# First full kernel: a two-layer transformer-conv GNN as dense masked attention, with a one-hot edge-count mask, hand-placed semaphores on five engines, and a residual layer norm

A Trainium2 kernel in raw Bass, reviewed for correctness before it was run.

## The reference

~~~python
import numpy as np
import jax
import jax.numpy as jnp
def _softmax(x, axis=-1):
    return jax.nn.softmax(x, axis=axis)
def _gelu(x):
    return jax.nn.gelu(x, approximate=True)
def _silu(x):
    return jax.nn.silu(x)
def _sigmoid(x):
    return jax.nn.sigmoid(x)
def _layernorm(x, axis=-1, eps=1e-05):
    m = jnp.mean(x, axis=axis, keepdims=True)
    v = jnp.var(x, axis=axis, keepdims=True)
    return (x - m) / jnp.sqrt(v + eps)
def _scatter_add(tgt, idx, src, axis=0):
    return tgt.at[idx].add(src)
def _segment_sum(src, seg, n):
    return jax.ops.segment_sum(src, seg, n)
kernel_name = 'mk_gnn_resnorm_d1_gnn_r16_6e1e0a'
def setup_inputs(seed: int=0):
    np.random.seed(seed)
    _w = jnp.asarray
    def _rec_inputs():
        import jax
        import jax.numpy as jnp
        _gk = jax.random.key(seed)
        x = -0.0008691 + 1 * jax.random.normal(jax.random.fold_in(_gk, 1), (3125, 128), jnp.float32)
        _s = jax.random.randint(jax.random.fold_in(_gk, 2), (50000,), 0, 3125, jnp.int32)
        _d = jax.random.randint(jax.random.fold_in(_gk, 3), (50000,), 0, 3125, jnp.int32)
        _loop = jnp.arange(3125, dtype=jnp.int32)
        src = jnp.concatenate([_s, _d, _loop])
        dst = jnp.concatenate([_d, _s, _loop])
        _o = jnp.argsort(dst, stable=True)
        src = src[_o]
        dst = dst[_o]
        return (x, src, dst)
    x, src, dst = _rec_inputs()
    def _L0_gnn_setup():
        import jax, jax.numpy as jnp
        import numpy as np
        N = 625
        E = 10000
        IN = 128
        H1, C1 = (4, 128)
        H2, C2 = (2, 128)
        def transformer_conv(x, src, dst, Wq, bq, Wk, bk, Wv, bv, Ws, bs, H, C, concat):
            n = x.shape[0]
            q = (x @ Wq + bq).reshape(n, H, C)
            k = (x @ Wk + bk).reshape(n, H, C)
            v = (x @ Wv + bv).reshape(n, H, C)
            alpha = jnp.einsum('ehc,ehc->eh', q[dst], k[src]) / jnp.sqrt(jnp.float32(C))
            amax = jax.ops.segment_max(alpha, dst, num_segments=n)
            amax = jax.lax.stop_gradient(jnp.where(jnp.isfinite(amax), amax, 0.0))
            p = jnp.exp(alpha - amax[dst])
            denom = jax.ops.segment_sum(p, dst, num_segments=n) + 1e-16
            out = jax.ops.segment_sum(p[:, :, None] * v[src], dst, num_segments=n)
            out = out / denom[:, :, None]
            out = out.reshape(n, H * C) if concat else out.mean(axis=1)
            return out + x @ Ws + bs
        key = jax.random.key(seed)
        ks = jax.random.split(key, 20)
        w = lambda k, s: jax.random.normal(k, s, jnp.float32) * 0.02
        inp = {'x': jax.random.normal(ks[0], (N, IN), jnp.float32), 'edge_index': jax.random.randint(ks[1], (2, E), 0, N, jnp.int32), 'Wq1': w(ks[2], (IN, H1 * C1)), 'bq1': w(ks[3], (H1 * C1,)), 'Wk1': w(ks[4], (IN, H1 * C1)), 'bk1': w(ks[5], (H1 * C1,)), 'Wv1': w(ks[6], (IN, H1 * C1)), 'bv1': w(ks[7], (H1 * C1,)), 'Ws1': w(ks[8], (IN, H1 * C1)), 'bs1': w(ks[9], (H1 * C1,)), 'Wq2': w(ks[10], (H1 * C1, H2 * C2)), 'bq2': w(ks[11], (H2 * C2,)), 'Wk2': w(ks[12], (H1 * C1, H2 * C2)), 'bk2': w(ks[13], (H2 * C2,)), 'Wv2': w(ks[14], (H1 * C1, H2 * C2)), 'bv2': w(ks[15], (H2 * C2,)), 'Ws2': w(ks[16], (H1 * C1, C2)), 'bs2': w(ks[17], (C2,))}
        return inp
    _L0_gnn_all = _L0_gnn_setup()
    _L0_gnn_in = {k: v for k, v in _L0_gnn_all.items() if k in ('Wq1', 'bq1', 'Wk1', 'bk1', 'Wv1', 'bv1', 'Ws1', 'bs1', 'Wq2', 'bq2', 'Wk2', 'bk2', 'Wv2', 'bv2', 'Ws2', 'bs2')}
    del _L0_gnn_all
    return {'x': x, 'src': src, 'dst': dst, 'L0_gnn_Wq1': _L0_gnn_in['Wq1'], 'L0_gnn_bq1': _L0_gnn_in['bq1'], 'L0_gnn_Wk1': _L0_gnn_in['Wk1'], 'L0_gnn_bk1': _L0_gnn_in['bk1'], 'L0_gnn_Wv1': _L0_gnn_in['Wv1'], 'L0_gnn_bv1': _L0_gnn_in['bv1'], 'L0_gnn_Ws1': _L0_gnn_in['Ws1'], 'L0_gnn_bs1': _L0_gnn_in['bs1'], 'L0_gnn_Wq2': _L0_gnn_in['Wq2'], 'L0_gnn_bq2': _L0_gnn_in['bq2'], 'L0_gnn_Wk2': _L0_gnn_in['Wk2'], 'L0_gnn_bk2': _L0_gnn_in['bk2'], 'L0_gnn_Wv2': _L0_gnn_in['Wv2'], 'L0_gnn_bv2': _L0_gnn_in['bv2'], 'L0_gnn_Ws2': _L0_gnn_in['Ws2'], 'L0_gnn_bs2': _L0_gnn_in['bs2']}
def reference(x, src, dst, L0_gnn_Wq1, L0_gnn_bq1, L0_gnn_Wk1, L0_gnn_bk1, L0_gnn_Wv1, L0_gnn_bv1, L0_gnn_Ws1, L0_gnn_bs1, L0_gnn_Wq2, L0_gnn_bq2, L0_gnn_Wk2, L0_gnn_bk2, L0_gnn_Wv2, L0_gnn_bv2, L0_gnn_Ws2, L0_gnn_bs2):
    import jax
    import jax.numpy as jnp
    def _L0_gnn_ref(x, edge_index, Wq1, bq1, Wk1, bk1, Wv1, bv1, Ws1, bs1, Wq2, bq2, Wk2, bk2, Wv2, bv2, Ws2, bs2):
        import jax, jax.numpy as jnp
        import numpy as np
        N = 625
        E = 10000
        IN = 128
        H1, C1 = (4, 128)
        H2, C2 = (2, 128)
        def transformer_conv(x, src, dst, Wq, bq, Wk, bk, Wv, bv, Ws, bs, H, C, concat):
            n = x.shape[0]
            q = (x @ Wq + bq).reshape(n, H, C)
            k = (x @ Wk + bk).reshape(n, H, C)
            v = (x @ Wv + bv).reshape(n, H, C)
            alpha = jnp.einsum('ehc,ehc->eh', q[dst], k[src]) / jnp.sqrt(jnp.float32(C))
            amax = jax.ops.segment_max(alpha, dst, num_segments=n)
            amax = jax.lax.stop_gradient(jnp.where(jnp.isfinite(amax), amax, 0.0))
            p = jnp.exp(alpha - amax[dst])
            denom = jax.ops.segment_sum(p, dst, num_segments=n) + 1e-16
            out = jax.ops.segment_sum(p[:, :, None] * v[src], dst, num_segments=n)
            out = out / denom[:, :, None]
            out = out.reshape(n, H * C) if concat else out.mean(axis=1)
            return out + x @ Ws + bs
        src, dst = (edge_index[0], edge_index[1])
        h = transformer_conv(x, src, dst, Wq1, bq1, Wk1, bk1, Wv1, bv1, Ws1, bs1, H1, C1, True)
        h = jax.nn.relu(h)
        out = transformer_conv(h, src, dst, Wq2, bq2, Wk2, bk2, Wv2, bv2, Ws2, bs2, H2, C2, False)
        return out
    edge_index = jnp.stack([src, dst])
    x = _layernorm(x + _L0_gnn_ref(x, edge_index, L0_gnn_Wq1, L0_gnn_bq1, L0_gnn_Wk1, L0_gnn_bk1, L0_gnn_Wv1, L0_gnn_bv1, L0_gnn_Ws1, L0_gnn_bs1, L0_gnn_Wq2, L0_gnn_bq2, L0_gnn_Wk2, L0_gnn_bk2, L0_gnn_Wv2, L0_gnn_bv2, L0_gnn_Ws2, L0_gnn_bs2), axis=-1)
    return x
_drawn_inputs = setup_inputs
def setup_inputs(seed=0):
    import zlib
    import numpy as np
    out = dict(_drawn_inputs(seed))
    spreads = {}
    factors = {'L0_gnn_Wq1': 8.0,
     'L0_gnn_bq1': 8.0,
     'L0_gnn_Wk1': 8.0,
     'L0_gnn_bk1': 64.0,
     'L0_gnn_Wv1': 4.489,
     'L0_gnn_bv1': 7.583,
     'L0_gnn_bs1': 8.0,
     'L0_gnn_Wq2': 8.0,
     'L0_gnn_bq2': 40.597,
     'L0_gnn_Wk2': 8.0,
     'L0_gnn_bk2': 64.0,
     'L0_gnn_bv2': 4.539,
     'L0_gnn_bs2': 2.871}
    for name, (base, spread) in spreads.items():
        noise = np.random.default_rng([zlib.crc32(name.encode()), seed]).standard_normal(out[name].shape)
        drawn = base * np.exp(spread * noise) if base else spread * noise
        out[name] = jnp.asarray(drawn.astype(out[name].dtype))
    for name, factor in factors.items():
        out[name] = (out[name] * factor).astype(out[name].dtype)
    return out
~~~

## The kernel

A first version; none has passed the check yet.

The kernel turns the sorted edge list into a dense log-multiplicity mask. For each window of 125 destinations it multiplies one-hot matrices on TensorE and takes `Ln(2*count + tiny)`, with a large negative value where no edge exists. Both graph-attention layers then run as dense attention over all 3125 sources, software-pipelined by one head so that scores of the next head overlap the probability-value product of the current one. Layer 1's activations go through DRAM in transposed form. Layer 2 averages its heads, adds skip and residual, and is normalised at the end.

~~~python
from contextlib import ExitStack
import concourse.bass as bass
import concourse.mybir as mybir
F32 = mybir.dt.float32
F16 = mybir.dt.float16
BF16 = mybir.dt.bfloat16
I32 = mybir.dt.int32
ALU = mybir.AluOpType
ACT = mybir.ActivationFunctionType
AX = mybir.AxisListType
RMAX = bass.bass_isa.ReduceOp.max
N = 3125
TP = 125
NT = N // TP
C = 128
H1, H2 = 4, 2
E = 103125
CE = 125
NCH = E // CE
CG = 11
CP = NCH // CG
PT = 4
PW = PT * TP
PIECES = [(a, min(a + PW, N)) for a in range(0, N, PW)]
NP = len(PIECES)
MID = N // 2
PAD = -3.0 * N
SCALE = float(C) ** -0.5
TINY = 2.0 ** -60
NEG_SLOPE = 1e30
NO_EDGE = 1e28
EPS_DENOM = 1e-16
EPS_NORM = 1e-5
def wait(eng, sem, value):
    if not (isinstance(value, int) and value <= 0):
        eng.wait_ge(sem, value)
def tiles_of(p):
    return range(PIECES[p][0] // TP, PIECES[p][1] // TP)
def build(nc, x, src, dst, Wq1, bq1, Wk1, bk1, Wv1, bv1, Ws1, bs1,
          Wq2, bq2, Wk2, bk2, Wv2, bv2, Ws2, bs2, out):
    mask_dram = nc.dram_tensor("mask_scratch", (NT, TP, N), F32, kind="Internal").ap()
    hT_dram = nc.dram_tensor("hT_scratch", (NT, C, H1 * TP), F32, kind="Internal").ap()
    with ExitStack() as ctx:
        def sb(name, shape, dt=F32):
            return ctx.enter_context(nc.sbuf_tensor(name, shape, dt))
        ident = sb("ident", [C, C])
        xres = sb("xres", [TP, NT, C])
        with ExitStack() as lay:
            def sb1(name, shape, dt=F32):
                return lay.enter_context(nc.sbuf_tensor(name, shape, dt))
            layer1 = {
                "featT": sb1("xT", [C, NT, 1, TP]),
                "KT": sb1("KT1", [C, H1, N]),
                "V": sb1("V1", [TP, NT, H1 * C]),
                "Wq": sb1("Wq1_sb", [C, 1, H1 * C]),
                "Ws": sb1("Ws1_sb", [C, 1, H1 * C]),
                "bq": sb1("bq1_sb", [C, H1]),
                "bs": sb1("bs1_sb", [TP, H1 * C]),
            }
            mask_and_projections(nc, x, src, dst, Wk1, bk1, Wv1, bv1, Wq1, bq1, Ws1, bs1, bs2,
                                 ident, xres, layer1, mask_dram)
            attention(nc, 1, H1, 1, layer1, mask_dram, ident, hT_dram=hT_dram)
        with ExitStack() as lay:
            def sb2(name, shape, dt=F32):
                return lay.enter_context(nc.sbuf_tensor(name, shape, dt))
            layer2 = {
                "featT": sb2("hT", [C, NT, H1, TP]),
                "KT": sb2("KT2", [C, H2, N]),
                "V": sb2("V2", [TP, NT, H2 * C]),
                "Wq": sb2("Wq2_sb", [C, H1, H2 * C]),
                "Ws": sb2("Ws2_sb", [C, H1, C]),
                "bq": sb2("bq2_sb", [C, H2]),
            }
            y = sb2("y", [TP, NT, C])
            stats = sb2("stats", [TP, NT, 6])
            projections2(nc, Wk2, bk2, Wv2, bv2, Wq2, bq2, Ws2, layer2, hT_dram)
            attention(nc, 2, H2, H1, layer2, mask_dram, ident, xres=xres, y=y, stats=stats)
            layer_norm(nc, y, stats, out)
def mask_and_projections(nc, x, src, dst, Wk, bk, Wv, bv, Wq, bq, Ws, bs, bs2,
                         ident, xres, L, mask_dram):
    xT, KT, V = L["featT"], L["KT"], L["V"]
    with ExitStack() as ctx:
        def sb(name, shape, dt=F32):
            return ctx.enter_context(nc.sbuf_tensor(name, shape, dt))
        def sem(name):
            return ctx.enter_context(nc.semaphore(name))
        Wk_sb, Wv_sb = sb("Wk1_sb", [C, H1 * C]), sb("Wv1_sb", [C, H1 * C])
        bk_sb, bv_sb = sb("bk1_sb", [C, H1]), sb("bv1_sb", [TP, H1 * C])
        bs2_sb = sb("bs2_sb", [TP, C])
        ends_i = sb("ends_i", [CP, 2, CG * CE], I32)
        ends_f = sb("ends_f", [CP, 2, CG * CE])
        dstE, srcE = sb("dstE", [CE, NCH + 1]), sb("srcE", [CE, NCH + 1])
        nodes = sb("nodes", [CE, N], F16)
        dst_hot = sb("dst_hot", [CE, 2, TP], BF16)
        src_hot = sb("src_hot", [CE, 2, N], BF16)
        zeros = sb("zeros", [CE, TP], BF16)
        log_sb = sb("log_sb", [TP, N])
        neg_sb = sb("neg_sb", [TP, 2, PW])
        tiny = sb("tiny", [TP, 1])
        win = sb("win", [CP, NT, CG])
        chunk_id = sb("chunk_id", [CP, CG])
        dmin, dmax = sb("dmin", [CP, CG]), sb("dmax", [CP, CG])
        below, touch, cand = (sb(n, [CP, NT, CG]) for n in ("below", "touch", "cand"))
        span, span_all = sb("span", [CP, 2, NT]), sb("span_all", [CP, 2, NT])
        first_c, steps_f, ends_cum, zero_row = (sb(n, [1, NT]) for n in ("first_c", "steps_f", "ends_cum", "zero_row"))
        end_c = sb("end_c", [1, NT])
        steps_i = sb("steps_i", [1, NT], I32)
        starts_f, offs_f = sb("starts_f", [1, NT]), sb("offs_f", [1, NT])
        table = sb("table", [1, 3, NT], I32)
        bank = [ctx.enter_context(nc.psum_tensor(f"mask_bank{i}", [C, 512], F32)) for i in range(8)]
        s_ends = [sem("dst_loaded"), sem("src_loaded")]
        s_x, s_wk, s_wv, s_bias, s_late = (sem(n) for n in ("x_loaded", "wk_loaded", "wv_loaded", "bias_loaded", "late_loaded"))
        s_ident0, s_ident, s_const = sem("ident_zeroed"), sem("ident_ready"), sem("const_ready")
        s_dve = sem("dve_chain")
        s_xtp, s_xt = sem("xT_in_psum"), sem("xT_ready")
        s_kp, s_k = sem("key_in_psum"), sem("key_ready")
        s_vp, s_v = sem("value_in_psum"), sem("value_ready")
        s_ep, s_e = sem("ends_in_psum"), sem("ends_ready")
        s_span, s_all = sem("span_ready"), sem("span_reduced")
        s_table = sem("table_ready")
        s_hot, s_hot_free = sem("hot_ready"), sem("hot_free")
        s_cnt, s_cnt_free = sem("count_ready"), sem("count_free")
        s_neg = sem("negative_ready")
        s_masked, s_stored = sem("mask_ready"), sem("mask_stored")
        def ends_in(eng, which, dram):
            eng.dma_start(ends_i[:, which, :], dram.rearrange("(p n) -> p n", p=CP)).then_inc(s_ends[which], 16)
        XG = 4
        x_groups = [range(a, min(a + XG, NT)) for a in range(0, NT, XG)]
        EG = 6
        e_groups = [(w, g, min(g + EG, CG)) for w in range(2) for g in range(0, CG, EG)]
        KB, VB, EB = (0, 1), (2, 3), (4, 5)
        with nc.Block() as block:
            @block.sync
            def _(sp):
                ends_in(sp, 0, dst)
                sp.dma_start(xres[:, :, :], x.rearrange("(t p) c -> p t c", p=TP)).then_inc(s_x, 16)
                ends_in(sp, 1, src)
                with sp.Fori(0, NT) as w:
                    sp.wait_ge(s_masked, (w + 1) * NP)
                    sp.dma_start(mask_dram[bass.ds(w, 1)].rearrange("a p n -> (a p) n"), log_sb[:, :]).then_inc(s_stored, 16)
                sp.wait_ge(s_stored, 16 * NT)
            @block.scalar
            def _(act):
                act.dma_start(Wk_sb[:, :], Wk).then_inc(s_wk, 16)
                act.dma_start(Wv_sb[:, :], Wv).then_inc(s_wv, 16)
                with nc.allow_non_contiguous_dma("small bias columns"):
                    act.dma_start(bk_sb[:, :], bk.rearrange("(h c) -> c h", c=C)).then_inc(s_bias, 16)
                    act.dma_start(L["bq"][:, :], bq.rearrange("(h c) -> c h", c=C)).then_inc(s_late, 16)
                act.dma_start(bv_sb[:, :], bv.partition_broadcast(TP)).then_inc(s_bias, 16)
                act.dma_start(bs2_sb[:, :], bs2.partition_broadcast(TP)).then_inc(s_bias, 16)
                act.dma_start(L["bs"][:, :], bs.partition_broadcast(TP)).then_inc(s_late, 16)
                act.dma_start(L["Wq"][:, 0, :], Wq).then_inc(s_late, 16)
                act.dma_start(L["Ws"][:, 0, :], Ws).then_inc(s_late, 16)
                for n, g in enumerate(x_groups):
                    act.wait_ge(s_xtp, n + 1)
                    act.copy(xT[:, g[0]:g[-1] + 1, 0, :].rearrange("c t n -> c (t n)"),
                             bank[EB[n % 2]][:, 0:len(g) * TP]).then_inc(s_xt, 1)
                act.wait_ge(s_bias, 48)
                for n in range(H1 * NP):
                    h, (a, b) = n // NP, PIECES[n % NP]
                    act.wait_ge(s_kp, n + 1)
                    act.activation(KT[:, h, a:b], bank[KB[n % 2]][:, 0:b - a], ACT.Identity,
                                   bias=bk_sb[:, h:h + 1]).then_inc(s_k, 1)
                act.wait_ge(s_late, 64)
                act.wait_ge(s_const, 3)
                with act.Fori(0, NT) as w:
                    act.wait_ge(s_stored, 16 * w)
                    for p, (a, b) in enumerate(PIECES):
                        act.wait_ge(s_cnt, NP * w + p + 1)
                        act.activation(log_sb[:, a:b], bank[p][0:TP, 0:b - a], ACT.Ln,
                                       bias=tiny[:, 0:1], scale=2.0).then_inc(s_cnt_free, 1)
            @block.gpsimd
            def _(pool):
                pool.memset(ident[:, :], 0.0).then_inc(s_ident0, 1)
                pool.wait_ge(s_ident0, 1)
                pool.affine_select(out=ident[:, :], in_=ident[:, :], compare_op=ALU.not_equal, fill=1.0, base=0,
                                   pattern=[[-1, C]], channel_multiplier=1).then_inc(s_ident, 1)
                pool.iota(win[:, :, :], [[TP, NT], [0, CG]], base=0, channel_multiplier=0,
                          allow_small_or_imprecise_dtypes=True).then_inc(s_const, 1)
                pool.iota(chunk_id[:, :], [[1, CG]], base=0, channel_multiplier=CG,
                          allow_small_or_imprecise_dtypes=True).then_inc(s_const, 1)
                pool.memset(tiny[:, :], TINY).then_inc(s_const, 1)
                pool.iota(nodes[:, :], [[1, N]], base=-MID, channel_multiplier=0,
                          allow_small_or_imprecise_dtypes=True).then_inc(s_const, 1)
                pool.wait_ge(s_span, 2)
                pool.partition_all_reduce(span_all[:, :, :].rearrange("p a t -> p (a t)"),
                                          span[:, :, :].rearrange("p a t -> p (a t)"), CP, RMAX).then_inc(s_all, 1)
                pool.wait_ge(s_bias, 48)
                pool.wait_ge(s_xtp, len(x_groups))
                pool.tensor_tensor(xres[:, :, :], xres[:, :, :],
                                   bs2_sb[:, :].unsqueeze(1).broadcast_to([TP, NT, C]), ALU.add).then_inc(s_const, 1)
                with pool.Fori(0, NT) as w:
                    for p, (a, b) in enumerate(PIECES):
                        pool.wait_ge(s_cnt_free, NP * (w + 1) + p + 1)
                        pool.tensor_scalar(neg_sb[:, p % 2, 0:b - a], log_sb[:, a:b], 0.0, NEG_SLOPE, ALU.min,
                                           ALU.mult).then_inc(s_neg, 1)
                        pool.wait_ge(s_neg, NP * w + p + 1)
                        pool.tensor_tensor(log_sb[:, a:b], log_sb[:, a:b], neg_sb[:, p % 2, 0:b - a],
                                           ALU.add).then_inc(s_masked, 1)
            @block.vector
            def _(dve):
                chain = [0]
                def link(ins):
                    chain[0] += 1
                    ins.then_inc(s_dve, 1)
                    dve.wait_ge(s_dve, chain[0])
                dve.memset(zeros[:, :], 0.0).then_inc(s_hot_free, 2)
                dve.memset(zero_row[:, :], 0.0).then_inc(s_cnt_free, NP)
                dve.memset(dstE[:, NCH:NCH + 1], PAD)
                dve.memset(srcE[:, NCH:NCH + 1], PAD)
                for which in range(2):
                    dve.wait_ge(s_ends[which], 16)
                    link(dve.tensor_copy(ends_f[:, which, :], ends_i[:, which, :]))
                    if which == 0:
                        d = ends_f[:, 0, :].rearrange("p (g e) -> p g e", g=CG)
                        dve.tensor_reduce(dmin[:, :], d, AX.X, ALU.min)
                        link(dve.tensor_reduce(dmax[:, :], d, AX.X, ALU.max))
                dve.wait_ge(s_const, 2)
                lo = dmin[:, :].unsqueeze(1).broadcast_to([CP, NT, CG])
                hi = dmax[:, :].unsqueeze(1).broadcast_to([CP, NT, CG])
                ids = chunk_id[:, :].unsqueeze(1).broadcast_to([CP, NT, CG])
                link(dve.tensor_tensor(below[:, :, :], lo, win[:, :, :], ALU.subtract))
                link(dve.tensor_scalar(below[:, :, :], below[:, :, :], float(TP), None, ALU.is_lt))
                link(dve.tensor_tensor(touch[:, :, :], hi, win[:, :, :], ALU.subtract))
                link(dve.scalar_tensor_tensor(touch[:, :, :], touch[:, :, :], 0.0, below[:, :, :], ALU.is_ge, ALU.mult))
                link(dve.scalar_tensor_tensor(cand[:, :, :], ids, -float(NCH), touch[:, :, :], ALU.add, ALU.mult))
                dve.tensor_reduce(span[:, 0, :], cand[:, :, :], AX.X, ALU.min, negate=True).then_inc(s_span, 1)
                link(dve.scalar_tensor_tensor(below[:, :, :], ids, 1.0, touch[:, :, :], ALU.add, ALU.mult))
                dve.tensor_reduce(span[:, 1, :], below[:, :, :], AX.X, ALU.max).then_inc(s_span, 1)
                for n, (which, g0, g1) in enumerate(e_groups):
                    dve.wait_ge(s_ep, n + 1)
                    to = (dstE, srcE)[which][:, 0:NCH].rearrange("e (p g) -> e g p", g=CG)[:, g0:g1, :]
                    dve.tensor_scalar(to, bank[6 + n % 2][0:CE, 0:(g1 - g0) * CP].rearrange("e (g p) -> e g p", p=CP),
                                      -float(MID), None, ALU.add).then_inc(s_e, 1)
                dve.wait_ge(s_all, 1)
                link(dve.tensor_scalar(first_c[:, :], span_all[0:1, 0, :], -1.0, float(NCH), ALU.mult, ALU.add))
                link(dve.tensor_scalar(first_c[:, :], first_c[:, :], float(NCH - 1), None, ALU.min))
                link(dve.tensor_tensor(end_c[:, :], span_all[0:1, 1, :], first_c[:, :], ALU.subtract))
                link(dve.tensor_scalar(end_c[:, :], end_c[:, :], 1.0, 1.0, ALU.max, ALU.add))
                link(dve.tensor_copy(steps_i[:, :], end_c[:, :]))
                link(dve.tensor_scalar(steps_i[:, :], steps_i[:, :], 1, None, ALU.arith_shift_right))
                link(dve.tensor_copy(steps_f[:, :], steps_i[:, :]))
                link(dve.tensor_tensor_scan(ends_cum[:, :], steps_f[:, :], zero_row[:, :], 0.0, ALU.add, ALU.add))
                link(dve.tensor_tensor(starts_f[:, :], ends_cum[:, :], steps_f[:, :], ALU.subtract))
                link(dve.scalar_tensor_tensor(offs_f[:, :], starts_f[:, :], -2.0, first_c[:, :], ALU.mult, ALU.add))
                dve.tensor_copy(table[:, 0, :], starts_f[:, :]).then_inc(s_table, 1)
                dve.tensor_copy(table[:, 1, :], ends_cum[:, :]).then_inc(s_table, 1)
                dve.tensor_copy(table[:, 2, :], offs_f[:, :]).then_inc(s_table, 1)
                dve.wait_ge(s_bias, 48)
                for t in range(NT):
                    dve.wait_ge(s_vp, t + 1)
                    dve.tensor_tensor(V[:, t, :], bank[VB[t % 2]][0:TP, :], bv_sb[:, :], ALU.add).then_inc(s_v, 1)
                dve.wait_ge(s_const, 4)
                dve.wait_ge(s_e, len(e_groups))
                dve.wait_ge(s_table, 3)
                with dve.Fori(0, NT) as w:
                    j0 = dve.value_load(table[0:1, 0, bass.ds(w, 1)], min_val=0, max_val=NCH * NT)
                    j1 = dve.value_load(table[0:1, 1, bass.ds(w, 1)], min_val=1, max_val=NCH * NT)
                    off = dve.value_load(table[0:1, 2, bass.ds(w, 1)], min_val=-2 * NCH * NT, max_val=NCH)
                    with dve.Fori(j0, j1) as j:
                        for u in range(2):
                            c = nc.s_assert_within(2 * j + off + u, 0, NCH, skip_runtime_bounds_check_because=
                                                   "the table's chunks end at NCH, the pad column")
                            dve.wait_ge(s_hot_free, 2 * j + u + 1)
                            dve.tensor_scalar(dst_hot[:, u, :], nodes[:, bass.ds(w * TP, TP)], dstE[:, bass.ds(c, 1)],
                                              None, ALU.is_equal)
                            dve.tensor_scalar(src_hot[:, u, :], nodes[:, :], srcE[:, bass.ds(c, 1)],
                                              None, ALU.is_equal).then_inc(s_hot, 1)
            @block.tensor
            def _(pe):
                pe.wait_ge(s_ident, 1)
                for n, (which, g0, g1) in enumerate(e_groups):
                    pe.wait_ge(s_dve, 1 if which == 0 else 3)
                    wait(pe, s_e, n - 1)
                    for g in range(g0, g1):
                        last = pe.transpose(bank[6 + n % 2][0:CE, (g - g0) * CP:(g - g0 + 1) * CP],
                                            ends_f[:, which, g * CE:(g + 1) * CE], ident[0:CP, 0:CP])
                    last.then_inc(s_ep, 1)
                pe.wait_ge(s_x, 16)
                for n, g in enumerate(x_groups):
                    wait(pe, s_xt, n - 1)
                    for t in g:
                        last = pe.transpose(bank[EB[n % 2]][:, (t - g[0]) * TP:(t - g[0] + 1) * TP],
                                            xres[:, t, :], ident[0:TP, 0:TP])
                    last.then_inc(s_xtp, 1)
                pe.wait_ge(s_xt, len(x_groups))
                pe.wait_ge(s_wk, 16)
                pe.wait_ge(s_wv, 16)
                xT_all = xT[:, :, 0, :].rearrange("c t n -> c (t n)")
                for n in range(H1 * NP):
                    h, (a, b) = n // NP, PIECES[n % NP]
                    wait(pe, s_k, n - 1)
                    pe.matmul(bank[KB[n % 2]][:, 0:b - a], Wk_sb[:, h * C:(h + 1) * C], xT_all[:, a:b],
                              start=True, stop=True).then_inc(s_kp, 1)
                    if n < NT:
                        wait(pe, s_v, n - 1)
                        pe.matmul(bank[VB[n % 2]][0:TP, :], xT[:, n, 0, :], Wv_sb[:, :],
                                  start=True, stop=True).then_inc(s_vp, 1)
                pe.wait_ge(s_k, H1 * NP)
                pe.wait_ge(s_v, NT)
                pe.wait_ge(s_e, len(e_groups))
                pe.wait_ge(s_table, 3)
                with pe.Fori(0, NT) as w:
                    j0 = pe.value_load(table[0:1, 0, bass.ds(w, 1)], min_val=0, max_val=NCH * NT)
                    j1 = pe.value_load(table[0:1, 1, bass.ds(w, 1)], min_val=1, max_val=NCH * NT)
                    for p, (a, b) in enumerate(PIECES):
                        pe.wait_ge(s_cnt_free, NP * w + p + 1)
                        pe.matmul(bank[p][0:TP, 0:b - a], zeros[:, :], nodes[:, a:b].bitcast(BF16),
                                  start=True, stop=False, skip_group_check=True)
                    with pe.Fori(j0, j1) as j:
                        for u in range(2):
                            pe.wait_ge(s_hot, 2 * j + u + 1)
                            for p, (a, b) in enumerate(PIECES):
                                last = pe.matmul(bank[p][0:TP, 0:b - a], dst_hot[:, u, :], src_hot[:, u, a:b],
                                                 start=False, stop=False, skip_group_check=True)
                            last.then_inc(s_hot_free, 1)
                    for p, (a, b) in enumerate(PIECES):
                        pe.matmul(bank[p][0:TP, 0:b - a], zeros[:, :], nodes[:, a:b].bitcast(BF16),
                                  start=False, stop=True, skip_group_check=True).then_inc(s_cnt, 1)
def projections2(nc, Wk, bk, Wv, bv, Wq, bq, Ws, L, hT_dram):
    hT, KT, V = L["featT"], L["KT"], L["V"]
    with ExitStack() as ctx:
        def sb(name, shape, dt=F32):
            return ctx.enter_context(nc.sbuf_tensor(name, shape, dt))
        def sem(name):
            return ctx.enter_context(nc.semaphore(name))
        Wk_sb, Wv_sb = sb("Wk2_sb", [C, H1, H2 * C]), sb("Wv2_sb", [C, H1, H2 * C])
        bk_sb, bv_sb = sb("bk2_sb", [C, H2]), sb("bv2_sb", [TP, H2 * C])
        bank = [ctx.enter_context(nc.psum_tensor(f"proj_bank{i}", [C, 512], F32)) for i in range(4)]
        s_h = [sem(f"h_loaded{p}") for p in range(NP)]
        s_w, s_bias, s_late = sem("w2_loaded"), sem("bias2_loaded"), sem("late2_loaded")
        s_kp, s_k = sem("key2_in_psum"), sem("key2_ready")
        s_vp, s_v = sem("value2_in_psum"), sem("value2_ready")
        with nc.Block() as block:
            @block.sync
            def _(sp):
                for p in range(NP):
                    t0, t1 = tiles_of(p)[0], tiles_of(p)[-1] + 1
                    sp.dma_start(hT[:, t0:t1, :, :].rearrange("c t h n -> c t (h n)"),
                                 hT_dram[t0:t1].rearrange("t c n -> c t n")).then_inc(s_h[p], 16)
            @block.scalar
            def _(act):
                act.dma_start(Wk_sb[:, :, :], Wk.rearrange("(k c) n -> c k n", c=C)).then_inc(s_w, 16)
                act.dma_start(Wv_sb[:, :, :], Wv.rearrange("(k c) n -> c k n", c=C)).then_inc(s_w, 16)
                with nc.allow_non_contiguous_dma("small bias columns"):
                    act.dma_start(bk_sb[:, :], bk.rearrange("(h c) -> c h", c=C)).then_inc(s_bias, 16)
                    act.dma_start(L["bq"][:, :], bq.rearrange("(h c) -> c h", c=C)).then_inc(s_late, 16)
                act.dma_start(bv_sb[:, :], bv.partition_broadcast(TP)).then_inc(s_bias, 16)
                act.dma_start(L["Wq"][:, :, :], Wq.rearrange("(k c) n -> c k n", c=C)).then_inc(s_late, 16)
                act.dma_start(L["Ws"][:, :, :], Ws.rearrange("(k c) n -> c k n", c=C)).then_inc(s_late, 16)
                act.wait_ge(s_bias, 32)
                for n in range(H2 * NP):
                    h, (a, b) = n % H2, PIECES[n // H2]
                    act.wait_ge(s_kp, n + 1)
                    act.activation(KT[:, h, a:b], bank[n % 2][:, 0:b - a], ACT.Identity,
                                   bias=bk_sb[:, h:h + 1]).then_inc(s_k, 1)
                act.wait_ge(s_late, 48)
            @block.vector
            def _(dve):
                dve.wait_ge(s_bias, 32)
                for t in range(NT):
                    dve.wait_ge(s_vp, t + 1)
                    dve.tensor_tensor(V[:, t, :], bank[2 + t % 2][0:TP, 0:H2 * C], bv_sb[:, :], ALU.add).then_inc(s_v, 1)
            @block.tensor
            def _(pe):
                pe.wait_ge(s_w, 32)
                n = 0
                for p, (a, b) in enumerate(PIECES):
                    pe.wait_ge(s_h[p], 16)
                    t0, t1 = tiles_of(p)[0], tiles_of(p)[-1] + 1
                    for h in range(H2):
                        wait(pe, s_k, n - 1)
                        for k in range(H1):
                            last = pe.matmul(bank[n % 2][:, 0:b - a], Wk_sb[:, k, h * C:(h + 1) * C],
                                             hT[:, t0:t1, k, :], start=k == 0, stop=k == H1 - 1)
                        last.then_inc(s_kp, 1)
                        n += 1
                    for t in tiles_of(p):
                        wait(pe, s_v, t - 1)
                        for k in range(H1):
                            last = pe.matmul(bank[2 + t % 2][0:TP, 0:H2 * C], hT[:, t, k, :], Wv_sb[:, k, :],
                                             start=k == 0, stop=k == H1 - 1)
                        last.then_inc(s_vp, 1)
def attention(nc, layer, H, KC, L, mask_dram, ident, hT_dram=None, xres=None, y=None, stats=None):
    featT, KT, V, Wq, Ws, bq = (L[n] for n in ("featT", "KT", "V", "Wq", "Ws", "bq"))
    W = H * C if layer == 1 else C
    LA = 4
    with ExitStack() as ctx:
        def sb(name, shape, dt=F32):
            return ctx.enter_context(nc.sbuf_tensor(f"{name}_l{layer}", shape, dt))
        def bank(name):
            return ctx.enter_context(nc.psum_tensor(f"{name}_l{layer}", [C, 512], F32))
        def sem(name):
            return ctx.enter_context(nc.semaphore(f"{name}_l{layer}"))
        QT = sb("QT", [C, H, TP])
        bq_s = sb("bq_scaled", [C, H])
        mask = sb("mask", [TP, N])
        prob = sb("prob", [TP, 2, N])
        probT = sb("probT", [TP, NP, PW])
        feat_now = sb("feat_now", [C, KC, TP])
        skip = sb("skip", [TP, W])
        rows = sb("rows", [TP, W])
        rowsT = sb("rowsT", [C, H * TP])
        piece_max = sb("piece_max", [TP, NP])
        neg_max = sb("neg_max", [TP, 2])
        total = sb("total", [TP, 2])
        denom, inv, weight = sb("denom", [TP, 1]), sb("inv", [TP, 1]), sb("weight", [TP, 1])
        S = [bank(f"score{i}") for i in range(3)]
        T = [bank(f"transposed{i}") for i in range(2)]
        O, B_q, B_skip = bank("output"), bank("query"), bank("skip_rows")
        s_mask = [sem("mask_a"), sem("mask_b")]
        s_feat = sem("feat_ready")
        s_bq = sem("query_bias_ready")
        s_qp, s_q = sem("query_in_psum"), sem("query_ready")
        s_score, s_seen, s_masked = sem("score_ready"), sem("score_seen"), sem("score_masked")
        s_max, s_exp = sem("max_ready"), sem("exp_ready")
        s_tp = [sem("transposed_for_act"), sem("transposed_for_dve")]
        s_t = [sem("probT_by_act"), sem("probT_by_dve")]
        s_pv = sem("values_summed")
        s_out = sem("rows_ready")
        s_sp, s_skip = sem("skip_in_psum"), sem("skip_ready")
        s_rp, s_r, s_stored = sem("rowsT_in_psum"), sem("rowsT_ready"), sem("rowsT_stored")
        s_w0, s_w1, s_w2, s_half = sem("denom_ready"), sem("inverse_ready"), sem("weight_ready"), sem("half_sum_ready")
        per = (NP - NP // 2, NP // 2)
        def over_tiles(eng, body):
            body(0)
            with eng.Fori(1, NT - 1) as t:
                body(t)
            body(NT - 1)
        def is_last(t):
            return isinstance(t, int) and t == NT - 1
        def is_first(t):
            return isinstance(t, int) and t == 0
        with nc.Block() as block:
            @block.sync
            def _(sp):
                def load_mask(t, half):
                    a, b = ((0, PIECES[LA][0]), (PIECES[LA][0], N))[half]
                    sp.dma_start(mask[:, a:b], mask_dram[bass.ds(t, 1)].rearrange("a p n -> (a p) n")[:, a:b]
                                 ).then_inc(s_mask[half], 16)
                def store_rowsT(t):
                    sp.wait_ge(s_r, t + 1)
                    sp.dma_start(hT_dram[bass.ds(t, 1)].rearrange("a p n -> (a p) n"), rowsT[:, :]).then_inc(s_stored, 16)
                def tile(t):
                    if not is_last(t):
                        for half in range(2):
                            sp.wait_ge(s_masked, NP * (H * t + H - 1) + (LA, NP)[half])
                            load_mask(t + 1, half)
                    if layer == 1:
                        store_rowsT(t)
                load_mask(0, 0)
                load_mask(0, 1)
                over_tiles(sp, tile)
                if layer == 1:
                    sp.wait_ge(s_stored, 16 * NT)
            @block.gpsimd
            def _(pool):
                def tile(t):
                    wait(pool, s_sp, t)
                    pool.tensor_copy(feat_now[:, :, :].rearrange("c k n -> c (k n)"),
                                     featT[:, bass.ds(t, 1), :, :].rearrange("c a k n -> c (a k n)")).then_inc(s_feat, 1)
                over_tiles(pool, tile)
            @block.scalar
            def _(act):
                def query(n, h):
                    act.wait_ge(s_qp, n + 1)
                    act.activation(QT[:, h, :], B_q[:, 0:TP], ACT.Identity, bias=bq_s[:, h:h + 1],
                                   scale=SCALE).then_inc(s_q, 1)
                def tile(t):
                    for h in range(H):
                        s = t * H + h
                        act.wait_ge(s_max, s + 1)
                        act.activation(prob[:, h % 2, :], prob[:, h % 2, :], ACT.Exp, bias=neg_max[:, h % 2:h % 2 + 1],
                                       accum_out=total[:, h % 2:h % 2 + 1]).then_inc(s_exp, 1)
                        if not is_last(t):
                            query(H + s, h)
                        for p in range(0, NP, 2):
                            a, b = PIECES[p]
                            act.wait_ge(s_tp[0], per[0] * s + p // 2 + 1)
                            wait(act, s_pv, NP * (s - 1) + p + 1)
                            act.copy(probT[:, p, 0:b - a], T[0][0:TP, 0:b - a]).then_inc(s_t[0], 1)
                act.mul(bq_s[:, :], bq[:, :], SCALE).then_inc(s_bq, 1)
                act.wait_ge(s_bq, 1)
                for h in range(H):
                    query(h, h)
                over_tiles(act, tile)
            @block.vector
            def _(dve):
                def masked_scores(s, h, first_of_tile, t):
                    for p, (a, b) in enumerate(PIECES):
                        if first_of_tile and p in (0, LA):
                            dve.wait_ge(s_mask[p // LA], 16 * (t + 1))
                        dve.wait_ge(s_score, NP * s + p + 1).then_inc(s_seen, 1)
                        dve.tensor_tensor_reduce(out=prob[:, h % 2, a:b], in0=S[p % 3][0:TP, 0:b - a], in1=mask[:, a:b],
                                                 scale=1.0, scalar=-3.0e38, op0=ALU.add, op1=ALU.max,
                                                 accum_out=piece_max[:, p:p + 1]).then_inc(s_masked, 1)
                    dve.wait_ge(s_masked, NP * (s + 1))
                    dve.tensor_reduce(neg_max[:, h % 2:h % 2 + 1], piece_max[:, :], AX.X, ALU.max,
                                      negate=True).then_inc(s_max, 1)
                def rows_transposed(t):
                    dve.wait_ge(s_rp, t + 1)
                    wait(dve, s_stored, 16 * t)
                    dve.tensor_scalar(rowsT[:, :], B_skip[:, 0:H * TP], 0.0, None, ALU.max).then_inc(s_r, 1)
                def tile(t):
                    for h in range(H):
                        s = t * H + h
                        if not (is_last(t) and h == H - 1):
                            masked_scores(s + 1, (h + 1) % H, h == H - 1, t + 1)
                        if layer == 1 and h == 0 and not is_first(t):
                            rows_transposed(t - 1)
                        for p in range(1, NP, 2):
                            a, b = PIECES[p]
                            dve.wait_ge(s_tp[1], per[1] * s + p // 2 + 1)
                            wait(dve, s_pv, NP * (s - 1) + p + 1)
                            dve.tensor_copy(probT[:, p, 0:b - a], T[1][0:TP, 0:b - a]).then_inc(s_t[1], 1)
                        if h == 0:
                            dve.wait_ge(s_sp, t + 1)
                            add = L["bs"][:, :] if layer == 1 else xres[:, bass.ds(t, 1), :].rearrange("p a c -> p (a c)")
                            dve.tensor_tensor(skip[:, :], B_skip[0:TP, 0:W], add, ALU.add).then_inc(s_skip, 1)
                        dve.wait_ge(s_exp, s + 1)
                        dve.tensor_scalar(denom[:, :], total[:, h % 2:h % 2 + 1], 1.0 if layer == 1 else float(H2),
                                          EPS_DENOM, ALU.mult, ALU.add).then_inc(s_w0, 1)
                        dve.wait_ge(s_w0, s + 1)
                        dve.reciprocal(inv[:, :], denom[:, :]).then_inc(s_w1, 1)
                        dve.wait_ge(s_w1, s + 1)
                        dve.scalar_tensor_tensor(weight[:, :], neg_max[:, h % 2:h % 2 + 1], NO_EDGE, inv[:, :],
                                                 ALU.is_lt, ALU.mult).then_inc(s_w2, 1)
                        dve.wait_ge(s_w2, s + 1)
                        dve.wait_ge(s_skip, t + 1)
                        dve.wait_ge(s_pv, NP * (s + 1))
                        o = O[0:TP, h * C:(h + 1) * C]
                        if layer == 1:
                            dve.scalar_tensor_tensor(rows[:, h * C:(h + 1) * C], o, weight[:, 0:1], skip[:, h * C:(h + 1) * C],
                                                     ALU.mult, ALU.add).then_inc(s_out, 1)
                        elif h == 0:
                            dve.scalar_tensor_tensor(rows[:, :], o, weight[:, 0:1], skip[:, :],
                                                     ALU.mult, ALU.add).then_inc(s_out, 1)
                        else:
                            dve.wait_ge(s_out, s)
                            yt = y[:, bass.ds(t, 1), :].rearrange("p a c -> p (a c)")
                            dve.scalar_tensor_tensor(yt, o, weight[:, 0:1], rows[:, :], ALU.mult, ALU.add).then_inc(s_out, 1)
                            dve.wait_ge(s_out, s + 1)
                            dve.bn_stats(stats[:, bass.ds(t, 1), :].rearrange("p a c -> p (a c)"), yt)
                masked_scores(0, 0, True, 0)
                over_tiles(dve, tile)
                if layer == 1:
                    rows_transposed(NT - 1)
            @block.tensor
            def _(pe):
                def query(n, t, h):
                    wait(pe, s_q, n)
                    for k in range(KC):
                        last = pe.matmul(B_q[:, 0:TP], Wq[:, k, h * C:(h + 1) * C],
                                         featT[:, bass.ds(t, 1), k, :].rearrange("c a n -> c (a n)"),
                                         start=k == 0, stop=k == KC - 1)
                    last.then_inc(s_qp, 1)
                def scores(s, h):
                    pe.wait_ge(s_q, s + 1)
                    for p, (a, b) in enumerate(PIECES):
                        back = (0, -2, -1)[p] if p < 3 else p - 2
                        wait(pe, s_masked, NP * s + back)
                        pe.matmul(S[p % 3][0:TP, 0:b - a], QT[:, h, :], KT[:, h, a:b],
                                  start=True, stop=True).then_inc(s_score, 1)
                def skip_product(t):
                    pe.wait_ge(s_feat, t + 1)
                    if layer == 1:
                        wait(pe, s_r, t)
                    else:
                        wait(pe, s_skip, t)
                    for k in range(KC):
                        last = pe.matmul(B_skip[0:TP, 0:W], feat_now[:, k, :], Ws[:, k, :], start=k == 0, stop=k == KC - 1)
                    last.then_inc(s_sp, 1)
                def rows_transposed(t):
                    pe.wait_ge(s_out, H * (t + 1))
                    for h in range(H):
                        last = pe.transpose(B_skip[:, h * TP:(h + 1) * TP], rows[:, h * C:(h + 1) * C], ident[0:TP, 0:TP])
                    last.then_inc(s_rp, 1)
                def transposes(s, p, h):
                    wait(pe, s_t[p % 2], per[p % 2] * s + p // 2)
                    for i, t in enumerate(tiles_of(p)):
                        last = pe.transpose(T[p % 2][0:TP, i * TP:(i + 1) * TP], prob[:, h % 2, t * TP:(t + 1) * TP],
                                            ident[0:TP, 0:TP])
                    last.then_inc(s_tp[p % 2], 1)
                def values(s, p, h):
                    pe.wait_ge(s_t[p % 2], per[p % 2] * s + p // 2 + 1)
                    if p == 0:
                        wait(pe, s_out, s - H + 1)
                    for i, t in enumerate(tiles_of(p)):
                        last = pe.matmul(O[0:TP, h * C:(h + 1) * C], probT[:, p, i * TP:(i + 1) * TP],
                                         V[:, t, h * C:(h + 1) * C], start=t == 0, stop=t == NT - 1)
                    last.then_inc(s_pv, 1)
                def tile(t):
                    for h in range(H):
                        s = t * H + h
                        if not (is_last(t) and h == H - 1):
                            scores(s + 1, (h + 1) % H)
                        if layer == 1 and h == 0 and not is_first(t):
                            rows_transposed(t - 1)
                        if not is_last(t):
                            query(H + s, t + 1, h)
                        pe.wait_ge(s_exp, s + 1)
                        for p in range(NP):
                            transposes(s, p, h)
                            if p > 0:
                                values(s, p - 1, h)
                            if p == 3 and h == 0:
                                skip_product(t)
                        values(s, NP - 1, h)
                for h in range(H):
                    query(h, 0, h)
                scores(0, 0)
                over_tiles(pe, tile)
                if layer == 1:
                    rows_transposed(NT - 1)
def layer_norm(nc, y, stats, out):
    with ExitStack() as ctx:
        moments = ctx.enter_context(nc.sbuf_tensor("moments", [TP, NT, 2], F32))
        dev = ctx.enter_context(nc.sbuf_tensor("dev", [TP, NT], F32))
        eps = ctx.enter_context(nc.sbuf_tensor("eps", [TP, 1], F32))
        s_eps, s_mom, s_dev, s_inv, s_y, s_outd = (ctx.enter_context(nc.semaphore(n)) for n in
                                             ("eps_ready", "moments_ready", "dev_ready", "inv_dev_ready", "y_ready", "out_stored"))
        with nc.Block() as block:
            @block.vector
            def _(dve):
                dve.memset(eps[:, :], EPS_NORM).then_inc(s_eps, 1)
                for t in range(NT):
                    dve.bn_aggr(moments[:, t, :], stats[:, t, :]).then_inc(s_mom, 1)
                dve.wait_ge(s_dev, 1)
                dve.reciprocal(dev[:, :], dev[:, :]).then_inc(s_inv, 1)
                dve.wait_ge(s_inv, 1)
                for t in range(NT):
                    dve.tensor_scalar(y[:, t, :], y[:, t, :], moments[:, t, 0:1], dev[:, t:t + 1],
                                      ALU.subtract, ALU.mult).then_inc(s_y, 1)
            @block.scalar
            def _(act):
                act.wait_ge(s_eps, 1)
                act.wait_ge(s_mom, NT)
                act.activation(dev[:, :], moments[:, :, 1], ACT.Sqrt, bias=eps[:, 0:1]).then_inc(s_dev, 1)
            @block.sync
            def _(sp):
                sp.wait_ge(s_y, NT)
                sp.dma_start(out.rearrange("(t p) c -> p t c", p=TP), y[:, :, :]).then_inc(s_outd, 16)
                sp.wait_ge(s_outd, 16)
_INS = ["x", "src", "dst"] + ["L0_gnn_" + a + b + n for n in "12" for a, b in
                              (("W", "q"), ("b", "q"), ("W", "k"), ("b", "k"), ("W", "v"), ("b", "v"), ("W", "s"), ("b", "s"))]
def kernel(**inputs):
    import numpy as _np
    import concourse.bacc as _bacc
    from concourse import mybir as _mybir
    from concourse.bass_utils import run_bass_kernel_spmd as _run
    nc = _bacc.Bacc("TRN2", target_bir_lowering=False, num_devices=1)
    arrays, args = {}, []
    for name in _INS:
        a = _np.ascontiguousarray(inputs[name])
        arrays[f"in_{name}"] = a
        args.append(nc.dram_tensor(f"in_{name}", a.shape, _mybir.dt.from_np(a.dtype), kind="ExternalInput").ap())
    args.append(nc.dram_tensor("out", (N, C), F32, kind="ExternalOutput").ap())
    build(nc, *args)
    r = _run(nc, [arrays], core_ids=[0])
    return r.results[0]["out"]
~~~

## The check

The check is the build for the chip, then a run in the instruction-level simulator with its race detector on. The run must end, and the outputs must be finite and agree with the reference within bounds. The ways it can end:

A. it passes
B. a data race: two accesses to the same memory (SBUF, PSUM or DRAM) that nothing orders, a PSUM bank conflict among them
C. a semaphore race: a wait that different increments can meet, or an increment or clear that is not ordered with a wait and can change what the wait sees
D. deadlock or hang: instructions wait on each other for ever, whether the build finds the cycle, the simulator stops, or the run times out
E. NaN or inf turns up in an output or on the way
F. wrong values: finite, but they differ from the reference by more than the check allows
G. a read of memory that was never written or still holds another tile's data, or an access out of bounds
H. the build refuses the kernel: no space, an operand or instruction that the hardware rules do not allow, or a check of the builder such as low-precision accumulation
I. the chip stops the program with an error

## The review, before the run

**Space.** The mask phase is the fullest. About 133.2 KB is held by `ident`, `xres` and layer 1, and about 77.9 KB by its own buffers. That makes roughly 211,100 of about 212,800 usable bytes per partition, which fits narrowly. Each phase uses at most eight PSUM banks.

**Mask phase.**
- `s_hot_free` starts at 2, and PE adds 1 per half step. DVE's wait `2*j + u + 1` therefore means half step k-2 was consumed. Safe.
- `s_cnt_free` starts at 7. PE at window w waits `NP*w+p+1`, and Pool waits one window later. Safe.
- `log_sb` is single. ACT waits `s_stored, 16*w`, and the store waits `s_masked`. Safe.
- `neg_sb` slot 0 is used by p=6 and then by the next p=0. The store and ACT's wait order the two.
- `nodes` reaches PE through Pool's later `s_all`, then DVE's `s_table`. This relies on in-order completion.
- `nodes.bitcast(BF16)`: the largest fp16 pattern is 0x661A, finite in bf16, so zeros times it gives 0.
- Chunk index `2*j+off+u` ends at most at 825, the pad column, which is written.
- Banks 0–6 are taken over only after `s_k`, `s_v`, `s_e` and `s_xt` reach their totals.

**Attention counts.**
- Score banks rotate by three. The `back` values (0, -2, -1, p-2) match the previous use of each bank.
- `probT[:, p]` waits for `s_pv` of the previous head. `T` banks wait at 4s or 3s plus p//2.
- `prob` halves: scores s+1 follow the transposes of s-1 in PE order.
- `QT`, `B_q`, `feat_now`, `rowsT`, the mask halves and `B_skip` each have a closing wait.
- Lookahead needs `s_q >= s+2`. Queries up to H+s-1 precede it, so H=2 does not deadlock.
- `piece_max` is rewritten by the first `tensor_tensor_reduce` of head 1 straight after head 0's reduce reads it. This is a same-engine write after read on DVE, probably accepted.

**Least trusted: the bank `O`.** All heads' outputs share this one bank. PE's guard is `wait(pe, s_out, s - H + 1)`, which protects only the same head's columns. The Trainium skill's PSUM page says PE writes and VectorE reads collide per bank and quadrant, even at disjoint columns.

In most steps a side path supplies the order. At step s+1, PE first issues scores s+2. Their piece 3 waits `s_masked >= NP*(s+2)+1`, and DVE produces that only after its read of `O` for head s.

The final step has no such path, because `if not (is_last(t) and h == H - 1)` drops the scores. Layer 1, s=99:
- `values(99, 0)` runs after `s_exp >= 100`, `s_t[1] >= 297` (for the preceding transposes), `s_t[0] >= 397` and `s_out >= 96`.
- DVE's three copies of step 98 already bring `s_t[1]` to 297, and they come before DVE's read of `O` for head 98.
- The exp of head 99 depends on `s_max` 100, also signalled earlier in step 98.

Nothing therefore orders the read of `O[:, 2C:3C]` by head 98 against PE's write of `O[:, 3C:4C]`. Layer 2 repeats it with s=49: the guard is 48, and head 48's read is uncovered. In time, the long exp keeps the two apart, so only an order-based detector that works by bank would report it.

**Numerics.** The factor 2 in the mask cancels in the softmax. Self-loops give every row an edge. Masked scores near -4e31 go to exp 0. Layer 2's denominator carries the head mean, and `bs2` is folded into `xres`. The layer norm chain is ordered.

**Builder risks.** These are the 3-D moving operand `hT[:, t0:t1, k, :]` against a 2-D output, `partition_all_reduce` on 75 channels, compute increments of 2 and 7, and negative `value_load` values.

Chances: A 37%, B 44%, C 3%, D 3%, E 1%, F 3%, G 1%, H 7%, I 1%.

Forecast: B

## The result

The version failed with a data race.

~~~text
RaceCondition: Single-core race (core 0)
WRITE(piece_max_l1) without proper synchronization with prior op READ(piece_max_l1) which is DVE instruction #1789, but this WRITE is only synchronized with DVE instructions through #1788.
Prior Instruction I-1166 : DVE TensorReduce wait:S[score_masked_l1]>=7 out=[dt.float32@neg_max_l1_set:[[2, 125], [1, 1]]] in=[dt.float32@piece_max_l1_set:[[7, 125], [1, 7]]] op=AluOpType.max axis=AxisListType.X negate=True  update:S[max_ready_l1]++1
Current Instruction I-1168 : DVE TENSOR_TENSOR_REDUCE_ADD_MAX out=[dt.float32@prob_l1_set+3125:[[6250, 125], [1, 500]], dt.float32@piece_max_l1_set:[[7, 125], [1, 1]]] in=[dt.float32@score0_l1_set:[[512, 125], [1, 500]], dt.float32@mask_l1_set:[[3125, 125], [1, 500]], -300000000000000000000000000000000000000, 1] isa_opcode=174 verify=True op_name=TENSOR_TENSOR_REDUCE_ADD_MAX rd1_en=True subdim=0 shape=CustomDveShape.TTSS imm2=0.0 row=1 perf_max=0 stateful=False 
~~~

## The repair

A later version passed the same check. Against the failing version:

~~~diff
--- before.py
+++ after.py
@@ -120,7 +120,7 @@
         s_table = sem("table_ready")
         s_hot, s_hot_free = sem("hot_ready"), sem("hot_free")
         s_cnt, s_cnt_free = sem("count_ready"), sem("count_free")
-        s_neg = sem("negative_ready")
+        s_neg, s_seen = sem("negative_ready"), sem("logarithm_seen")
         s_masked, s_stored = sem("mask_ready"), sem("mask_stored")
         def ends_in(eng, which, dram):
             eng.dma_start(ends_i[:, which, :], dram.rearrange("(p n) -> p n", p=CP)).then_inc(s_ends[which], 16)
@@ -191,7 +191,7 @@
                                    bs2_sb[:, :].unsqueeze(1).broadcast_to([TP, NT, C]), ALU.add).then_inc(s_const, 1)
                 with pool.Fori(0, NT) as w:
                     for p, (a, b) in enumerate(PIECES):
-                        pool.wait_ge(s_cnt_free, NP * (w + 1) + p + 1)
+                        pool.wait_ge(s_cnt_free, NP * (w + 1) + p + 1).then_inc(s_seen, 1)
                         pool.tensor_scalar(neg_sb[:, p % 2, 0:b - a], log_sb[:, a:b], 0.0, NEG_SLOPE, ALU.min,
                                            ALU.mult).then_inc(s_neg, 1)
                         pool.wait_ge(s_neg, NP * w + p + 1)
@@ -401,13 +401,14 @@
         skip = sb("skip", [TP, W])
         rows = sb("rows", [TP, W])
         rowsT = sb("rowsT", [C, H * TP])
-        piece_max = sb("piece_max", [TP, NP])
+        piece_max = sb("piece_max", [TP, 2, NP])
         neg_max = sb("neg_max", [TP, 2])
         total = sb("total", [TP, 2])
         denom, inv, weight = sb("denom", [TP, 1]), sb("inv", [TP, 1]), sb("weight", [TP, 1])
-        S = [bank(f"score{i}") for i in range(3)]
+        S = [bank(f"score{i}") for i in range(2)]
         T = [bank(f"transposed{i}") for i in range(2)]
-        O, B_q, B_skip = bank("output"), bank("query"), bank("skip_rows")
+        O = [bank(f"output{i}") for i in range(2)]
+        B_q, B_skip = bank("query"), bank("skip_rows")
         s_mask = [sem("mask_a"), sem("mask_b")]
         s_feat = sem("feat_ready")
         s_bq = sem("query_bias_ready")
@@ -487,15 +488,16 @@
             @block.vector
             def _(dve):
                 def masked_scores(s, h, first_of_tile, t):
+                    wait(dve, s_max, s - 1)
                     for p, (a, b) in enumerate(PIECES):
                         if first_of_tile and p in (0, LA):
                             dve.wait_ge(s_mask[p // LA], 16 * (t + 1))
                         dve.wait_ge(s_score, NP * s + p + 1).then_inc(s_seen, 1)
-                        dve.tensor_tensor_reduce(out=prob[:, h % 2, a:b], in0=S[p % 3][0:TP, 0:b - a], in1=mask[:, a:b],
+                        dve.tensor_tensor_reduce(out=prob[:, h % 2, a:b], in0=S[p % 2][0:TP, 0:b - a], in1=mask[:, a:b],
                                                  scale=1.0, scalar=-3.0e38, op0=ALU.add, op1=ALU.max,
-                                                 accum_out=piece_max[:, p:p + 1]).then_inc(s_masked, 1)
+                                                 accum_out=piece_max[:, h % 2, p:p + 1]).then_inc(s_masked, 1)
                     dve.wait_ge(s_masked, NP * (s + 1))
-                    dve.tensor_reduce(neg_max[:, h % 2:h % 2 + 1], piece_max[:, :], AX.X, ALU.max,
+                    dve.tensor_reduce(neg_max[:, h % 2:h % 2 + 1], piece_max[:, h % 2, :], AX.X, ALU.max,
                                       negate=True).then_inc(s_max, 1)
                 def rows_transposed(t):
                     dve.wait_ge(s_rp, t + 1)
@@ -528,7 +530,7 @@
                         dve.wait_ge(s_w2, s + 1)
                         dve.wait_ge(s_skip, t + 1)
                         dve.wait_ge(s_pv, NP * (s + 1))
-                        o = O[0:TP, h * C:(h + 1) * C]
+                        o = O[h % 2][0:TP, 0:C]
                         if layer == 1:
                             dve.scalar_tensor_tensor(rows[:, h * C:(h + 1) * C], o, weight[:, 0:1], skip[:, h * C:(h + 1) * C],
                                                      ALU.mult, ALU.add).then_inc(s_out, 1)
@@ -557,9 +559,9 @@
                 def scores(s, h):
                     pe.wait_ge(s_q, s + 1)
                     for p, (a, b) in enumerate(PIECES):
-                        back = (0, -2, -1)[p] if p < 3 else p - 2
+                        back = (0, -1)[p] if p < 2 else p - 1
                         wait(pe, s_masked, NP * s + back)
-                        pe.matmul(S[p % 3][0:TP, 0:b - a], QT[:, h, :], KT[:, h, a:b],
+                        pe.matmul(S[p % 2][0:TP, 0:b - a], QT[:, h, :], KT[:, h, a:b],
                                   start=True, stop=True).then_inc(s_score, 1)
                 def skip_product(t):
                     pe.wait_ge(s_feat, t + 1)
@@ -584,9 +586,9 @@
                 def values(s, p, h):
                     pe.wait_ge(s_t[p % 2], per[p % 2] * s + p // 2 + 1)
                     if p == 0:
-                        wait(pe, s_out, s - H + 1)
+                        wait(pe, s_out, s - 1)
                     for i, t in enumerate(tiles_of(p)):
-                        last = pe.matmul(O[0:TP, h * C:(h + 1) * C], probT[:, p, i * TP:(i + 1) * TP],
+                        last = pe.matmul(O[h % 2][0:TP, 0:C], probT[:, p, i * TP:(i + 1) * TP],
                                          V[:, t, h * C:(h + 1) * C], start=t == 0, stop=t == NT - 1)
                     last.then_inc(s_pv, 1)
                 def tile(t):
~~~

## Which parts matter

Each of these was run through the same check:

- only the part of the repair at lines 408 to 410 (from `S = [bank(f"score{i}") for i in range(3)]`) of the failing version: was refused by the build ("IndexError: list index out of range /   line 62, in build: attention(nc, 1, H1, 1, layer1, mask_dram, ident, hT_dram=hT_dram) /   line 488, in attention: @block.vector")
- only the part of the repair at lines 490 to 498 (from `for p, (a, b) in enumerate(PIECES):`) of the failing version: was refused by the build ("IndexError: too many indices for AP: access pattern is 2-dimensional, but 3 were indexed /   line 62, in build: attention(nc, 1, H1, 1, layer1, mask_dram, ident, hT_dram=hT_dram) /   line 487, in attention: @block.vector")
- only the part of the repair at lines 531 to 531 (from `o = O[0:TP, h * C:(h + 1) * C]`) of the failing version: was refused by the build ("IndexError: too many indices for AP: access pattern is 1-dimensional, but 2 were indexed /   line 487, in attention: @block.vector /   line 545, in _: over_tiles(dve, tile)")
- only the part of the repair at lines 560 to 589 (from `back = (0, -2, -1)[p] if p < 3 else p - 2`) of the failing version: was refused by the build ("IndexError: too many indices for AP: access pattern is 1-dimensional, but 2 were indexed /   line 612, in _: over_tiles(pe, tile) /   line 426, in over_tiles: body(0)")
- the repair without its part at lines 194 to 404 (from `pool.wait_ge(s_cnt_free, NP * (w + 1) + p + 1)`) of the failing version: was refused by the build ("IndexError: too many indices for AP: access pattern is 2-dimensional, but 3 were indexed /   line 62, in build: attention(nc, 1, H1, 1, layer1, mask_dram, ident, hT_dram=hT_dram) /   line 488, in attention: @block.vector")
- the repair without its part at lines 408 to 410 (from `S = [bank(f"score{i}") for i in range(3)]`) of the failing version: was refused by the build ("IndexError: too many indices for AP: access pattern is 1-dimensional, but 2 were indexed /   line 487, in attention: @block.vector /   line 546, in _: over_tiles(dve, tile)")

## Why

**The fault.** `piece_max = sb("piece_max", [TP, NP])` is a single buffer reused for every head. In `masked_scores`, the seven `tensor_tensor_reduce` instructions of a head write its columns through `accum_out=piece_max[:, p:p + 1]`. The `tensor_reduce` into `neg_max` then reads all seven. Nothing makes the next head's first write wait for that read.

**The two instructions.** The prior one is the `tensor_reduce` waiting for `score_masked_l1` >= 7. Since the code waits for `NP * (s + 1)`, that is s = 0. The current one writes `prob_l1+3125`, the second half of `prob`, and column 0 of `piece_max`. That is s = 1, p = 0.

DVE runs `masked_scores(0, 0, True, 0)` and then enters `tile(0)`, which begins with `masked_scores(1, 1, ...)`. The two touch with no other DVE work between.

**What the write had waited for.** Its wait is `s_score >= 7*1 + 0 + 1 = 8`. PE issues that score after `s_masked >= NP*1 + 0 = 7`, which the seventh `tensor_tensor_reduce` of head 0 gives. The reduce's own wait on 7 gives the same. So DVE has evidence of its own instructions up to that seventh one and not of the reduce behind it. That matches "only synchronized with DVE instructions through #1788", with the read as #1789.

Pieces 1 and 2 are no better: their `back` values -2 and -1 need only 5 and 6. Piece 3 needs 8, which follows the reduce.

**Why the start of the pipeline.** By the same counting, later heads look covered. Between the reduce of head s and the first write of head s + 1, DVE passes waits such as `dve.wait_ge(s_w0, ...)` on its own later instructions. The exposed place is the prologue, once per layer.

**The repair.** `piece_max` becomes `[TP, 2, NP]`, indexed by `h % 2`. Head 1 now writes a slot that no reduce has read. `wait(dve, s_max, s - 1)` makes head s wait for the reduce of head s - 2, the last reader of that slot, since that reduce is increment s - 1. H is 4 or 2, so the parity of h equals that of s. This orders the accesses; it does not merely hide them.

The smallest repair the evidence supports is the single buffer with `wait(dve, s_max, s)` at the top of `masked_scores` (not run). From the counting above, the second slot without the wait might also do (not run).

**The other lines.** `O` gets two banks, and `wait(pe, s_out, s - 1)` waits for the reader of head s - 2, which used the same bank. `S` drops from three banks to two, with new `back` values, so the total stays at eight. None of this touches `piece_max`. In the mask phase, `.then_inc(s_seen, 1)` is added to a wait, and no line shown waits on that semaphore.

**What the evidence does not settle.** Every partial version run was refused by the build, because allocations and their uses were split apart. Those runs show which lines belong together and do not show what each one cures. The failing run names only one race. Whether the shared `O` bank would have been reported next is open, and so is what the mask-phase change is for; the mask phase runs before attention, and the report names nothing in it.

## On a chip

Harm from this pair is unlikely but not shown either way. The Trainium skill's VectorE page measures stale data for same-engine reads after writes without a semaphore, but gives no measurement for a write after a read. By the code, the reduce reads seven columns per partition, while the later instruction streams up to 500 before its final maximum is known, so the ordering complaint may be the checker's alone.

## The review in hindsight

The letter was right, but the main argument rested on another place. The review found the exact pair: "`piece_max` is rewritten by the first `tensor_tensor_reduce` of head 1 straight after head 0's reduce reads it." It then dropped it with "This is a same-engine write after read on DVE, probably accepted." That assumed the checker takes program order on one engine as enough.

The same count the review applied to `O` would have shown that no wait orders the pair. Head 1's piece 0 needs `s_score >= 8`, PE gives that after `s_masked >= 7`, and 7 is reached before the reduce. The reduce signals only `s_max`, and DVE never waits on `s_max`. The kernel also places explicit waits between dependent DVE instructions throughout, as in `dve.wait_ge(s_masked, NP * (s + 1))` and `link`, a sign that program order was not being relied on.

The finding on `O`, that the last step loses its ordering, is sound as counted, and the repair changes that area. No run shows that the checker would have reported it.

## What to carry to other kernels

In hand-synchronised code, treat a write after a read on the same engine as needing an order of its own; this race detector reported one on DVE. For every small buffer reused per trip, name the semaphore that its last reader, or a later compute instruction of the reader's engine, increments and find the wait on it, direct or through other engines, before the next writer. Check the prologue separately, because a software pipeline's steady-state waits can cover a reuse that its first two trips leave bare. A semaphore raised by the instruction just before the reader proves nothing about the reader.
